# Sparse path: first-spike gather made unconditional, clearing reduced to the second gather buffer and rescheduled on ScalarE, address arithmetic and one PSUM evacuation adapted

A Trainium2 kernel in Tile, reviewed for correctness before it was run.

## The reference

~~~python
import numpy as np
import jax
import jax.numpy as jnp
def _softmax(x, axis=-1):
    return jax.nn.softmax(x, axis=axis)
def _gelu(x):
    return jax.nn.gelu(x, approximate=True)
def _silu(x):
    return jax.nn.silu(x)
def _sigmoid(x):
    return jax.nn.sigmoid(x)
def _layernorm(x, axis=-1, eps=1e-05):
    m = jnp.mean(x, axis=axis, keepdims=True)
    v = jnp.var(x, axis=axis, keepdims=True)
    return (x - m) / jnp.sqrt(v + eps)
def _scatter_add(tgt, idx, src, axis=0):
    return tgt.at[idx].add(src)
def _segment_sum(src, seg, n):
    return jax.ops.segment_sum(src, seg, n)
kernel_name = 'mk_adaln_ffn_d1_seqx_r4_637a3e'
def setup_inputs(seed: int=0):
    np.random.seed(seed)
    _w = jnp.asarray
    def _rec_inputs():
        import jax
        import jax.numpy as jnp
        _rk = jax.random.key(seed)
        x = -0.000125 + 0.9999 * jax.random.normal(jax.random.fold_in(_rk, 1), (32, 64, 256), jnp.float32)
        _lenS = 64 - jax.random.randint(jax.random.fold_in(_rk, 7), (32,), 0, max(1, 64 // 4) + 1, jnp.int32)
        _lenS2 = 64 - jax.random.randint(jax.random.fold_in(_rk, 8), (32,), 0, max(1, 64 // 4) + 1, jnp.int32)
        cond_1024 = jax.random.uniform(jax.random.fold_in(_rk, 11), (32, 256), jnp.float32, 0.0, 0.999927)
        return (x, cond_1024)
    x, cond_1024 = _rec_inputs()
    def _L0_cond_setup():
        import jax, jax.numpy as jnp
        import numpy as np
        DT = 0.001
        key = jax.random.key(seed)
        k1, k2 = jax.random.split(key)
        inputs = jax.random.normal(k1, (16, 512, 256), dtype=jnp.float32)
        initial_state = jax.random.uniform(k2, (16, 256), dtype=jnp.float32)
        return {'inputs': inputs, 'initial_state': initial_state}
    _L0_cond_all = _L0_cond_setup()
    _L0_cond_in = {k: v for k, v in _L0_cond_all.items() if k in ()}
    del _L0_cond_all
    def _L0_ffn_setup():
        import jax, jax.numpy as jnp
        import numpy as np
        HID, FFN, E, K = (256, 1024, 8, 2)
        CAP_FACTOR = 1.25
        key = jax.random.key(seed)
        k1, k2, k3, k4 = jax.random.split(key, 4)
        B, T = (4, 512)
        x = jax.random.normal(k1, (B, T, HID), dtype=jnp.float32)
        router_w = jax.random.normal(k2, (E, HID), dtype=jnp.float32) * 0.02
        w1 = jax.random.normal(k3, (E, HID, FFN), dtype=jnp.float32) * 0.02
        w2 = jax.random.normal(k4, (E, FFN, HID), dtype=jnp.float32) * 0.02
        return {'x': x, 'router_w': router_w, 'w1': w1, 'w2': w2}
    _L0_ffn_all = _L0_ffn_setup()
    _L0_ffn_in = {k: v for k, v in _L0_ffn_all.items() if k in ('router_w', 'w1', 'w2')}
    del _L0_ffn_all
    return {'x': x, 'cond_1024': cond_1024, 'L0_ffn_router_w': _L0_ffn_in['router_w'], 'L0_ffn_w1': _L0_ffn_in['w1'], 'L0_ffn_w2': _L0_ffn_in['w2']}
def reference(x, cond_1024, L0_ffn_router_w, L0_ffn_w1, L0_ffn_w2):
    import jax
    import jax.numpy as jnp
    def _L0_cond_ref(inputs, initial_state):
        import jax, jax.numpy as jnp
        import numpy as np
        DT = 0.001
        rates = jax.nn.relu(inputs) * DT
        c = initial_state[:, None, :] + jnp.cumsum(rates, axis=1)
        fl = jnp.floor(c)
        prev = jnp.concatenate([jnp.floor(initial_state)[:, None, :], fl[:, :-1, :]], axis=1)
        spikes = fl - prev
        return spikes / DT
    def _L0_ffn_ref(x, router_w, w1, w2):
        import jax, jax.numpy as jnp
        import numpy as np
        HID, FFN, E, K = (256, 1024, 8, 2)
        CAP_FACTOR = 1.25
        B, T, H = x.shape
        N = B * T
        x_flat = x.reshape(N, H)
        C = max(1, int(CAP_FACTOR * N / E * K))
        logits = x_flat @ router_w.T
        probs = jax.nn.softmax(logits, axis=-1)
        top_v, top_i = jax.lax.top_k(probs, K)
        top_v = top_v / jnp.sum(top_v, axis=-1, keepdims=True)
        out = jnp.zeros_like(x_flat)
        for k in range(K):
            eid = top_i[:, k]
            gate = top_v[:, k]
            onehot = jax.nn.one_hot(eid, E, dtype=jnp.int32)
            pos = jnp.take_along_axis(jnp.cumsum(onehot, axis=0), eid[:, None], axis=1)[:, 0] - 1
            keep = pos < C
            slot = jnp.where(keep, eid * C + pos, E * C)
            buf = jnp.zeros((E * C + 1, H), dtype=x.dtype).at[slot].add(x_flat * keep[:, None].astype(x.dtype))
            expert_in = buf[:E * C].reshape(E, C, H)
            h = jax.nn.gelu(jnp.einsum('ech,ehf->ecf', expert_in, w1), approximate=False)
            y = jnp.einsum('ecf,efh->ech', h, w2)
            tok = y.reshape(E * C, H)[jnp.minimum(slot, E * C - 1)]
            out = out + tok * (gate * keep.astype(x.dtype))[:, None]
        return out.reshape(B, T, H)
    x = x + _L0_ffn_ref(_L0_cond_ref(x, cond_1024), L0_ffn_router_w, L0_ffn_w1, L0_ffn_w2)
    return x
_drawn_inputs = setup_inputs
def setup_inputs(seed=0):
    import zlib
    import numpy as np
    out = dict(_drawn_inputs(seed))
    spreads = {}
    factors = {}
    for name, (base, spread) in spreads.items():
        noise = np.random.default_rng([zlib.crc32(name.encode()), seed]).standard_normal(out[name].shape)
        drawn = base * np.exp(spread * noise) if base else spread * noise
        out[name] = jnp.asarray(drawn.astype(out[name].dtype))
    for name, factor in factors.items():
        out[name] = (out[name] * factor).astype(out[name].dtype)
    return out
~~~

## The kernel before

This version passed the check below.

Parts that the change does not touch are left out, as marked.

~~~python
from contextlib import ExitStack
import concourse.bass as bass
import concourse.tile as tile
from concourse import mybir
from concourse._compat import with_exitstack
from concourse.masks import make_identity, make_upper_triangular
F32 = mybir.dt.float32
BF16 = mybir.dt.bfloat16
I32 = mybir.dt.int32
U32 = mybir.dt.uint32
AF = mybir.ActivationFunctionType
ALU = mybir.AluOpType
AX = mybir.AxisListType
PSUM = bass.MemoryType.PSUM
DT = 0.001
INV_DT = 999.99995
TINY = 2.0**-126
CAP_FACTOR = 1.25
def tiles_at_most(N, E, K):
    return (K * N + E * 127) // 128
@with_exitstack
def adaln_ffn_kernel(
# ... lines 23 to 30 left out
):
    nc = tc.nc
    P = 128
    B, T, H = x.shape
    E, _, FF = w1.shape
    N = B * T
    NB = N // P
    HC = H // P
    FC = FF // P
    WE = HC * FF
    assert WE == FC * H
    of = out.rearrange("b t h -> (b t) h")
    const = ctx.enter_context(tc.tile_pool(name="const", bufs=1))
    wpool = ctx.enter_context(tc.tile_pool(name="weights", bufs=1))
    dram = ctx.enter_context(tc.tile_pool(name="dram", bufs=1, space=bass.MemoryType.DRAM))
    cond_sb = const.tile([B, H], F32, name="cond_sb")
    nc.scalar.dma_start(cond_sb, cond)
    x_sb = const.tile([P, NB, H], F32, name="x_sb")
    def halves(ap, s):
        for r in range(2):
            there = ap[r * B // 2 : (r + 1) * B // 2].rearrange("s t h -> t s h")[:, s, :]
            yield there, x_sb[r * T : (r + 1) * T, s, :]
    for s in (slice(0, 2), slice(2, 4), slice(4, 8), slice(8, 12), slice(12, 16)):
        for there, here in halves(x, s):
            nc.sync.dma_start(here, there)
    rw_sb = const.tile([E, H], F32, name="rw_sb")
    nc.scalar.dma_start(rw_sb, router_w)
    w2_sb = wpool.tile([P, E * WE], F32, name="w2_sb")
    for e in range(E):
# ... lines 60 to 62 left out
        )
    for s in (slice(0, 8), slice(8, 16)):
        for there, here in halves(out, s):
            nc.sync.dma_start(there, here)
    spk_dram = dram.tile([N, H], F32, name="spk_dram")
    y_dram = dram.tile([tiles_at_most(N, E, 2) * P, H], F32, name="y_dram")
    shape = (B, T, H, E, FF)
    bad_i = const.tile([P, 1], I32, name="bad_i")
    sparse(tc, x_sb, cond_sb, rw_sb, w1.rearrange("e h f -> (e h) f"), w2_sb, of, bad_i, shape)
    bad = nc.values_load(
        bad_i[0:1, 0:1],
        min_val=0,
        max_val=16 * P,
        skip_runtime_bounds_check_because="it is a count of flags, at most 16 in a partition",
    )
    with tc.If(bad > 0):
        general(tc, x, x_sb, cond_sb, rw_sb, w1, w2_sb, out, spk_dram, y_dram, shape)
SB = 32
RE = 64
@with_exitstack
def sparse(ctx, tc, x_sb, cond_sb, rw_sb, w1r, w2_sb, of, bad_i, shape):
    nc = tc.nc
    P = 128
    B, T, H, E, FF = shape
    K = 2
    N = B * T
    NB = N // P
    HC = H // P
    FC = FF // P
    WE = HC * FF
    CAP = max(1, int(CAP_FACTOR * N / E * K))
    JT = NB * SB // P
    BT = NB // JT
    U = E // 2
    FAR = 4096.0
    assert E * H <= FAR
    sc = ctx.enter_context(tc.tile_pool(name="sc", bufs=1))
    warm = sc.tile([P, 4], F32, name="warm")
    nc.vector.memset(warm, 0.0)
    nc.scalar.activation(warm, warm, AF.Sqrt)
    busy = sc.tile([P, 512], BF16, name="busy")
    nc.vector.memset(busy, 0.0)
    selc = sc.tile([3 * B, B], BF16, name="selc")
    selt = sc.tile([3 * B, B, T], BF16, name="selt")
    nc.gpsimd.memset(selc, 0.0)
    def diagonal(ap, base, value):
        nc.gpsimd.affine_select(
            out=ap,
            in_=ap,
            compare_op=ALU.not_equal,
            fill=value,
            base=base,
            pattern=[[-1, ap.shape[1]]],
            channel_multiplier=1,
# ... lines 117 to 119 left out
    trib = sc.tile([P, T], F32, name="trib")
    nc.gpsimd.memset(trib, 1.0)
    for r in range(2):
        nc.gpsimd.affine_select(
# ... lines 124 to 126 left out
            fill=0.0,
            base=0,
            pattern=[[1, T]],
            channel_multiplier=-1,
        )
    for q in range(4):
        s = slice(q * B // 4, (q + 1) * B // 4)
        spread = nc.vector.tensor_copy(selt[:, s, :], selc[:, s].unsqueeze(2).to_broadcast([3 * B, B // 4, T]))
    dm = sc.tile([P, P], BF16, name="dm")
    dmt = sc.tile([P, P], BF16, name="dmt")
    nc.gpsimd.memset(dm, 0.0)
    nc.gpsimd.memset(dmt, 0.0)
    for j in range(P // T):
        s = slice(j * T, (j + 1) * T)
        diagonal(dm[s, s], 0, 1.0)
        diagonal(dm[s, s], 1, -1.0)
        diagonal(dmt[s, s], 0, 1.0)
        diagonal(dmt[s, s], -1, -1.0)
    ident = sc.tile([P, P], F32, name="ident")
    make_identity(nc, ident)
    tri = sc.tile([P, P], BF16, name="tri")
    make_upper_triangular(nc, tri)
    ones = sc.tile([P, P], BF16, name="ones")
    nc.gpsimd.memset(ones, 1.0)
    def iota(out, pattern, base=0, channel_multiplier=0):
        nc.gpsimd.iota(
            out,
            pattern=pattern,
            base=base,
            channel_multiplier=channel_multiplier,
            allow_small_or_imprecise_dtypes=True,
        )
    iota_s = sc.tile([P, SB, BT], BF16, name="iota_s")
    iota(iota_s, [[1, SB], [0, BT]], base=1)
    iota_r = sc.tile([P, RE, JT], BF16, name="iota_r")
    iota(iota_r, [[1, RE], [0, JT]], base=1)
    iota_f = sc.tile([P, RE, JT], F32, name="iota_f")
    iota(iota_f, [[1, RE], [0, JT]], base=1)
    place = sc.tile([P, 1], BF16, name="place")
    iota(place, [[1, 1]], channel_multiplier=1)
    blk = sc.tile([P, JT], F32, name="blk")
    blk_i = sc.tile([P, JT], I32, name="blk_i")
    nc.gpsimd.iota(blk_i, pattern=[[0, JT]], base=0, channel_multiplier=1)
    blk_j = sc.tile([P, JT], F32, name="blk_j")
    iota(blk_j, [[BT, JT]])
    half = sc.tile([P, 2], F32, name="half")
    nc.gpsimd.memset(half, 0.0)
    for d in range(2):
        nc.gpsimd.memset(half[d * RE : (d + 1) * RE, d : d + 1], 1.0)
    w1_row = sc.tile([P, U], F32, name="w1_row")
    for d in range(2):
        iota(w1_row[d * RE : (d + 1) * RE, :], [[2 * H, U]], base=d * H + int(FAR))
    cols = sc.tile([P, HC, 4], BF16, name="cols")
    hid = sc.tile([P, HC], I32, name="hid")
    nc.gpsimd.iota(hid, pattern=[[P, HC]], base=0, channel_multiplier=1)
    nc.gpsimd.memset(cols[:, :, 0], 1.0)
    nc.gpsimd.tensor_copy(cols[:, :, 1], hid)
    hsq = sc.tile([P, HC], I32, name="hsq")
    nc.gpsimd.tensor_tensor(hsq, hid, hid, ALU.mult)
    srank = sc.tile([P, 1], I32, name="srank")
    turn = sc.tile([P, 1], F32, name="turn")
    turn_r = sc.tile([P, SB, BT], F32, name="turn_r")
    iota(turn_r, [[1, SB], [SB, BT]])
    trs = sc.tile([P, P], BF16, name="trs")
    def rest_of_constants():
        nc.vector.tensor_scalar(hid, hsq, 8, None, ALU.logical_shift_right)
        nc.vector.tensor_copy(cols[:, :, 2], hid)
# ... lines 194 to 201 left out
    gp = ctx.enter_context(tc.tile_pool(name="gp", bufs=1))
    w1g = gp.tile([P, U, 2, FF], F32, name="w1g")
    def clear(u):
        for k in range(2):
            nc.scalar.copy(w1g[:, u, k, :], warm[:, 0:1].to_broadcast([P, FF]))
    hit = sc.tile([P, U, 2, RE, JT], BF16, name="hit")
    gate = sc.tile([P, U], F32, name="gate")
    same = sc.tile([P, U, P], F32, name="same")
    use = sc.tile([P, U], F32, name="use")
    idx_s = sc.tile([P, U], U32, name="idx_s")
    def pieces(out3, of, tmp):
        nc.vector.tensor_copy(out3[0], of)
        nc.vector.tensor_tensor(tmp, of, out3[0], ALU.subtract)
        nc.vector.tensor_copy(out3[1], tmp)
        nc.vector.tensor_tensor(tmp, tmp, out3[1], ALU.subtract)
        return nc.vector.tensor_copy(out3[2], tmp)
    big = ctx.enter_context(tc.tile_pool(name="big", bufs=1))
    with ExitStack() as s1:
        work = s1.enter_context(tc.tile_pool(name="work", bufs=6))
        ps_m = s1.enter_context(tc.tile_pool(name="ps_m", bufs=2, space=PSUM))
        ps_s = s1.enter_context(tc.tile_pool(name="ps_s", bufs=2, space=PSUM))
        s0 = ExitStack()
        ps_c = s0.enter_context(tc.tile_pool(name="ps_c", bufs=4, space=PSUM))
        def small(name, cols):
            t = ps_s.tile([P, 512], F32, tag="small", name=name)
            return t[:, :cols]
        def spin(n):
            for _ in range(n):
                spin_ps = ps_m.tile([P, 512], F32, tag="mid", name="spin_ps")
                nc.tensor.matmul(spin_ps, busy[:, :P], busy, start=True, stop=True)
        spin(8)
        con = big.tile([3 * B, H], BF16, name="con")
        ctmp = big.tile([B, H], F32, name="ctmp")
        with tc.issue_after(spread.ins):
            split = pieces([con[c * B : (c + 1) * B, :] for c in range(3)], cond_sb, ctmp)
        ge = big.tile([P, NB, H], BF16, name="ge")
        sums = big.tile([P, NB], BF16, name="sums")
        nb = P // T
        for g in range(NB // 2):
            rel = work.tile([P, 2, H], F32, name="rel")
            made = nc.scalar.activation(rel, x_sb[:, 2 * g : 2 * g + 2, :], AF.Relu, scale=DT)
            cs = [ps_c.tile([P, 512], F32, name="cs")[:, :H] for _ in range(2)]
            for r in range(2):
                i = g + r * NB // 2
                nc.tensor.matmul(
# ... lines 247 to 249 left out
                    start=True,
                    stop=False,
                )
            for r in range(2):
                for c in range(2):
                    summed = nc.tensor.matmul(
                        cs[r][c * T : (c + 1) * T, :],
                        trib[r * T : (r + 1) * T, :],
                        rel[r * T : (r + 1) * T, c, :],
                        start=False,
                        stop=True,
                    )
# ... lines 262 to 269 left out
        ps_s2 = s1.enter_context(tc.tile_pool(name="ps_s2", bufs=4, space=PSUM))
        def later(name, cols):
            t = ps_s2.tile([P, 512], F32, tag="later", name=name)
            return t[:, :cols]
        with tc.issue_after(made.ins):
            clear(0)
        C = 3 * E + 4
        rwt = big.tile([P, HC, E], F32, name="rwt")
        rtmp = big.tile([P, HC, E], F32, name="rtmp")
        rwc = big.tile([P, HC, C], BF16, name="rwc")
        tp = small("rwt_ps", HC * E).rearrange("p (c e) -> p c e", e=E)
        with tc.issue_after(first_half[1].ins):
            for c in range(HC):
                nc.tensor.transpose(tp[:, c, :], rw_sb[:, c * P : (c + 1) * P], ident[:E, :E])
        with tc.issue_after(first_half[0].ins):
            nc.vector.tensor_scalar(rwt, tp, INV_DT, None, ALU.mult)
            pieces([rwc[:, :, c * E : (c + 1) * E] for c in range(3)], rwt, rtmp)
# ... lines 287 to 290 left out
        live = big.tile([P, NB], BF16, name="live")
# ... lines 292 to 294 left out
        rk = big.tile([P, NB], BF16, name="rk")
        nc.vector.tensor_tensor(rk, rank, live, ALU.mult)
        sel = big.tile([P, JT, SB, BT], BF16, name="sel")
        nc.vector.tensor_tensor(
            sel,
            rk.rearrange("p (j q) -> p j q", q=BT).unsqueeze(2).to_broadcast([P, JT, SB, BT]),
            iota_s.unsqueeze(1).to_broadcast([P, JT, SB, BT]),
            ALU.is_equal,
        )
        seld = big.tile([P, JT, SB, BT], BF16, name="seld")
        for d in range(2):
            s = slice(d * JT // 2, (d + 1) * JT // 2)
            sd_ps = ps_m.tile([P, JT // 2 * P], F32, tag="mid", name=f"sd_ps{d}")
            nc.tensor.matmul(sd_ps, dmt, sel[:, s].rearrange("p j s q -> p (j s q)"), start=True, stop=True)
            copy = nc.vector.tensor_copy if d == 0 else nc.scalar.copy
            copy(seld[:, s].rearrange("p j s q -> p (j s q)"), sd_ps)
        spt = big.tile([P, JT, HC, P], BF16, name="spt")
        for j in range(JT):
            sp_ps = ps_m.tile([P, HC, SB, BT], F32, tag="mid", name=f"sp_ps{j}")
            for c in range(HC):
                for q in range(BT):
# ... lines 316 to 321 left out
                    )
            copy = nc.vector.tensor_copy if j % 2 == 0 else nc.scalar.copy
            copied = copy(spt[:, j].rearrange("p c s -> p (c s)"), sp_ps.rearrange("p c s q -> p (c s q)"))
        def bc(ap, n):
            return ap.unsqueeze(2).to_broadcast([P, ap.shape[1], n])
        lg_ps = later("lg_ps", JT * C).rearrange("p (j c) -> p j c", c=C)
        for j in range(JT):
# ... lines 329 to 345 left out
        empty = big.tile([P, JT], F32, name="empty")
        lg = big.tile([P, JT, E], F32, name="lg")
        best = big.tile([P, JT, 8], F32, name="best")
        two = big.tile([P, K, JT], F32, name="two")
        oh = big.tile([P, K, JT, E], BF16, name="oh")
# ... lines 351 to 356 left out
        nc.vector.scalar_tensor_tensor(
            two,
            empty.unsqueeze(1).to_broadcast([P, K, JT]),
            1e30,
            best[:, :, :K].rearrange("p j k -> p k j"),
# ... lines 362 to 364 left out
        nc.vector.tensor_tensor(
            oh,
            lg.unsqueeze(1).to_broadcast([P, K, JT, E]),
            two.unsqueeze(3).to_broadcast([P, K, JT, E]),
            ALU.is_equal,
        )
        cum_ps = later("cum_ps", K * JT * E).rearrange("p (k j e) -> p k j e", k=K, e=E)
        for k in range(K):
            nc.tensor.matmul(
# ... lines 374 to 376 left out
                start=True,
                stop=False,
            )
            for j in range(JT - 1):
                nc.tensor.matmul(
                    cum_ps[:, k, j + 1 :, :],
                    ones,
                    oh[:, k, j, :].unsqueeze(1).to_broadcast([P, JT - 1 - j, E]),
                    start=False,
                    stop=(k == 0 and j == JT - 2),
                )
            if k == 1:
                for j in range(JT):
                    nc.tensor.matmul(
                        cum_ps[:, k],
                        ones,
                        oh[:, 0, j, :].unsqueeze(1).to_broadcast([P, JT, E]),
                        start=False,
                        stop=(j == JT - 1),
                    )
        info = big.tile([P, JT, 6], BF16, name="info")
        dec = big.tile([P, 2, JT], F32, name="dec")
        sums_h = big.tile([P, JT, 4], F32, name="sums_h")
# ... lines 400 to 403 left out
        nc.vector.scalar_tensor_tensor(dec[:, 0], dec[:, 0], 2.0, dec[:, 1], ALU.mult, ALU.subtract)
        nc.vector.tensor_scalar(dec[:, 0], dec[:, 0], 0.0, None, ALU.max)
        root = nc.scalar.activation(dec[:, 0], dec[:, 0], AF.Sqrt)
        with tc.issue_after(root.ins):
            for u in range(1, U):
                clear(u)
        nc.vector.tensor_tensor(info[:, :, 0], dec[:, 0], s1c, ALU.add)
        nc.vector.scalar_tensor_tensor(info[:, :, 1], s1c, 2.0, info[:, :, 0], ALU.mult, ALU.subtract)
        nc.gpsimd.memset(info[:, :, 2], 1.0)
# ... lines 413 to 415 left out
        row2 = big.tile([P, K, JT, E], F32, name="row2")
        row = big.tile([P, U, 2, JT], BF16, name="row")
# ... lines 418 to 423 left out
        )
        ri_ps = later("ri_ps", U * 6).rearrange("p (u c) -> p u c", c=6)
        idx = big.tile([P, U, 2], U32, name="idx")
        at = big.tile([P, U, 2], F32, name="at")
        def slots_to_rows(u, j):
            return hit[:, u, :, :, j].rearrange("p d r -> p (d r)")
        def addresses(s, n):
            nc.vector.scalar_tensor_tensor(
                at[:, s], ri_ps[:, s, 0:2], 0.5, bc(w1_row[:, s], 2), ALU.mult, ALU.add
            )
            return nc.vector.scalar_tensor_tensor(
                idx[:, s], ri_ps[:, s, 2:4], -FAR, at[:, s], ALU.mult, ALU.add
            )
        for u in range(U):
            struck = nc.vector.tensor_tensor(
                hit[:, u],
                row[:, u].unsqueeze(2).to_broadcast([P, 2, RE, JT]),
                (iota_r if u < 2 else iota_f).unsqueeze(1).to_broadcast([P, 2, RE, JT]),
                ALU.is_equal,
            )
            if u > 1:
                tc.add_manual_dep(
                    struck.ins,
                    placed.ins.name,
                    mybir.DependencyInfo(mybir.DependencyClass.NoSync, mybir.DependencyReason.DATA),
                    reason="the first addresses go first",
                )
            for j in range(JT):
                told = nc.tensor.matmul(
                    ri_ps[:, u, :], slots_to_rows(u, j), info[:, j, :], start=(j == 0), stop=(j == JT - 1)
                )
            if u == 1:
                placed = addresses(slice(0, 1), 1)
        placed = addresses(slice(1, U), U - 1)
        for u in range(U):
            for k in range(2):
                nc.gpsimd.indirect_dma_start(
                    out=w1g[:, u, k, :],
                    out_offset=None,
                    in_=w1r,
                    in_offset=bass.IndirectOffsetOnAxis(ap=idx[:, u, k : k + 1], axis=0),
                    bounds_check=E * H - 1,
                    oob_is_err=False,
                )
        s1.enter_context(tc.issue_after(placed.ins))
        g1 = big.tile([P, JT], F32, name="g1")
        g0 = big.tile([P, JT], F32, name="g0")
        gap = big.tile([P, JT], F32, name="gap")
        nc.vector.tensor_tensor(gap, best[:, :, 1], best[:, :, 0], ALU.subtract)
        with tc.issue_after(root.ins):
            nc.scalar.activation(g1, gap, AF.Exp)
        nc.scalar.activation(warm, g1, AF.Gelu)
        nc.vector.tensor_scalar(g0, g1, 1.0, None, ALU.add)
        nc.vector.reciprocal(g0, g0)
        nc.vector.tensor_tensor(g1, g1, g0, ALU.mult)
        before = big.tile([P, JT], F32, name="before")
        tok = big.tile([P, JT], F32, name="tok")
# ... lines 481 to 486 left out
        pos = big.tile([P, K, JT], F32, name="pos")
        for k in range(K):
            nc.vector.tensor_tensor(pos[:, k, :], cum_ps[:, k, :, k], before, ALU.add)
        nc.vector.tensor_tensor(pos[:, 1, :], pos[:, 1, :], t0_ps[:, 1:2].to_broadcast([P, JT]), ALU.subtract)
        g = big.tile([P, K, JT, E], F32, name="g")
        for k, gk in enumerate((g0, g1)):
            nc.vector.tensor_tensor(g[:, k], oh[:, k], bc(gk, E), ALU.mult)
            nc.vector.scalar_tensor_tensor(
                g[:, k, :, k], pos[:, k, :], float(CAP), g[:, k, :, k], ALU.is_le, ALU.mult
            )
        gsum = big.tile([P, JT, E], F32, name="gsum")
        nc.vector.tensor_tensor(gsum, g[:, 0], g[:, 1], ALU.add)
        gpc = big.tile([P, JT, E, 3], BF16, name="gpc")
# ... lines 500 to 510 left out
        gd = big.tile([P, U, 2], F32, name="gd")
# ... lines 512 to 514 left out
        same_ps = ps_m.tile([P, U, P], F32, tag="mid", name="same_ps")
        for u in range(U):
            for j in range(JT):
                h_uj = slots_to_rows(u, j)
                with tc.issue_after(told.ins):
                    alike = nc.tensor.matmul(same_ps[:, u, :], h_uj, h_uj, start=(j == 0), stop=(j == JT - 1))
        with tc.issue_after(alike.ins):
            spin(12)
        nc.scalar.copy(same, same_ps)
        ri = big.tile([P, U, 6], F32, name="ri")
        nc.vector.tensor_copy(ri, ri_ps)
    with ExitStack() as s2:
        fw = s2.enter_context(tc.tile_pool(name="fw", bufs=2))
        ps_ht = s2.enter_context(tc.tile_pool(name="ps_ht", bufs=3, space=PSUM))
        ps_e = s2.enter_context(tc.tile_pool(name="ps_e", bufs=1, space=PSUM))
        ps_y = s2.enter_context(tc.tile_pool(name="ps_y", bufs=2, space=PSUM))
        def hidden(u):
            h = fw.tile([P, FF], F32, name="h")
            for f in range(FF // 512):
                s = slice(f * 512, (f + 1) * 512)
                summed = nc.vector.tensor_tensor(w1g[:, u, 0, s], w1g[:, u, 0, s], w1g[:, u, 1, s], ALU.add)
                nc.scalar.activation(h[:, s], w1g[:, u, 0, s], AF.Gelu, scale=INV_DT)
            return h, summed
        def turn(u, h):
            ht = fw.tile([P, FC, P], F32, name="ht")
            for f in range(FF // 512):
                ht_ps = ps_ht.tile([P, 4, P], F32, name="ht_ps")
                for q in range(4):
                    nc.tensor.transpose(ht_ps[:, q, :], h[:, (4 * f + q) * P : (4 * f + q + 1) * P], ident)
                if f == 0:
                    copied = nc.vector.tensor_copy(ht[:, 4 * f : 4 * f + 4, :], ht_ps)
                else:
                    turned = nc.scalar.copy(ht[:, 4 * f : 4 * f + 4, :], ht_ps)
            g = slice(u * NB // U, (u + 1) * NB // U)
            junk = fw.tile([P, NB // U * H], BF16, name="junk")
            with tc.issue_after(turned.ins):
                nc.scalar.activation(
                    junk,
# ... lines 553 to 556 left out
                )
            return ht, copied
        def second(u, ht, y_ps, qs):
            for q in qs:
                for d in range(2):
                    w = (2 * u + d) * WE + q * H
                    nc.tensor.matmul(
                        y_ps[d * RE : (d + 1) * RE, :],
                        ht[:, q, d * RE : (d + 1) * RE],
                        w2_sb[:, w : w + H],
                        start=(q == 0),
                        stop=(q == FC - 1),
                    )
        def gated(u, y_ps):
            y = fw.tile([P, H], F32, name="y")
            nc.vector.tensor_scalar(y, y_ps, gate[:, u : u + 1], None, ALU.mult)
            return y
        def give(u, y):
            o_ps = ps_y.tile([P, H], F32, name="o_ps")
            nc.tensor.matmul(o_ps, same[:, u, :], y, start=True, stop=True)
            o = fw.tile([P, H], F32, name="o")
            nc.vector.tensor_scalar(o, o_ps, use[:, u : u + 1], None, ALU.mult)
# ... lines 579 to 585 left out
        xlim = big.tile([P, 1], F32, name="xlim")
        nc.gpsimd.memset(xlim, -0.9 / (T * DT))
        xhigh = big.tile([P, U], F32, name="xhigh")
        ht, copied = turn(0, hidden(0)[0])
        with tc.issue_after(copied.ins):
            h, summed = hidden(1)
        late = ExitStack()
        late.enter_context(tc.issue_after(summed.ins))
        twice = big.tile([P, U], F32, name="twice")
        nc.vector.tensor_reduce(twice, same[:, :, :RE], AX.X, ALU.add)
        nc.vector.tensor_scalar(twice, twice, half[:, 1:2], None, ALU.mult)
        nc.vector.tensor_tensor(use, ri[:, :, 2], twice, ALU.subtract)
        dead = big.tile([P, 2], BF16, name="dead")
        nc.vector.tensor_scalar(dead, live[:, 0:2], -1.0, 1.0, ALU.mult, ALU.add)
        dr_ps = ps_e.tile([P, 2], F32, tag="e", name="dr_ps")
        nc.tensor.matmul(dr_ps, tri, dead, start=True, stop=True)
        drk = big.tile([P, 2], BF16, name="drk")
        nc.vector.tensor_tensor(drk, dr_ps, dead, ALU.mult)
        dsel = big.tile([P, 2, RE], BF16, name="dsel")
        nc.vector.tensor_tensor(
            dsel,
            drk.unsqueeze(2).to_broadcast([P, 2, RE]),
            iota_r[:, :, 0].unsqueeze(1).to_broadcast([P, 2, RE]),
            ALU.is_equal,
        )
        dt_ps = ps_e.tile([P, 1], F32, tag="e", name="dt_ps")
        nc.tensor.matmul(dt_ps, dsel.rearrange("p d r -> p (d r)"), place, start=True, stop=True)
        dtok = big.tile([P, 1], F32, name="dtok")
        nc.vector.scalar_tensor_tensor(dtok, half[:, 1:2], float(P), dt_ps, ALU.mult, ALU.add)
        rtok = big.tile([P, U], F32, name="rtok")
# ... lines 616 to 619 left out
        flag = big.tile([P, 10], BF16, name="flag")
        nc.gpsimd.memset(flag, 0.0)
        worst = big.tile([P, 8], F32, name="worst")
        def check(n, op, value, col, parts=P):
            nc.vector.tensor_scalar(
                flag[:parts, n : n + 1], worst[:parts, col : col + 1], value, None, op
# ... lines 626 to 634 left out
        nc.vector.tensor_reduce(worst[:, 5:6], row2, AX.XYZ, ALU.max)
        check(5, ALU.is_gt, float(RE), 5)
        cnt = big.tile([P, JT, E], F32, name="cnt")
        nc.vector.tensor_tensor(cnt, oh[:, 0], oh[:, 1], ALU.add)
        red = big.tile([P, JT], F32, name="red")
        nc.vector.tensor_reduce(red, cnt, AX.X, ALU.add)
        nc.vector.tensor_reduce(worst[:, 6:7], red, AX.X, ALU.max)
        check(6, ALU.is_gt, 2.5, 6)
        nc.vector.tensor_reduce(worst[:, 7:8], gap, AX.X, ALU.min)
        check(7, ALU.is_lt, -60.0, 7)
        late.close()
        done = None
        for u in range(U):
            y_ps = ps_y.tile([P, H], F32, name="y_ps")
# ... lines 649 to 661 left out
        bad_ps = ps_e.tile([P, 10], F32, tag="e", name="bad_ps")
        nc.tensor.matmul(bad_ps, ones, flag, start=True, stop=True)
        nbad = big.tile([P, 1], F32, name="nbad")
# ... lines 665 to 667 left out
def general(ctx, tc, x, x_sb, cond_sb, rw_sb, w1, w2_sb, out, spk_dram, y_dram, shape):
    nc = tc.nc
    P = 128
    B, T, H, E, FF = shape
    K = 2
    N = B * T
    NB = N // P
    HC = H // P
    FC = FF // P
    WE = HC * FF
    CAP = max(1, int(CAP_FACTOR * N / E * K))
    NT = tiles_at_most(N, E, K)
    MAXT = -(-min(K * CAP, N) // P)
    GB = 4
    NG = NB // GB
    BG = GB * P // T
    of = out.rearrange("b t h -> (b t) h").rearrange("(i p) h -> p i h", p=P)
    gc = ctx.enter_context(tc.tile_pool(name="gc", bufs=1))
    nc.sync.dma_start(x_sb, x.rearrange("b t h -> (b t) h").rearrange("(i p) h -> p i h", p=P))
    w1_sb = gc.tile([P, E * WE], F32, name="w1_sb")
# ... lines 688 to 692 left out
    ident = gc.tile([P, P], F32, name="ident")
    make_identity(nc, ident)
    tri = gc.tile([P, P], F32, name="tri")
    make_upper_triangular(nc, tri)
    trib = gc.tile([P, P], F32, name="trib")
# ... lines 698 to 700 left out
    ones = gc.tile([P, P], F32, name="ones")
    nc.gpsimd.memset(ones, 1.0)
    def iota_f(name, shape, pattern, base=0, channel_multiplier=0):
        t_i = gc.tile(shape, I32, name=name + "_i")
        nc.gpsimd.iota(t_i, pattern=pattern, base=base, channel_multiplier=channel_multiplier)
        t_f = gc.tile(shape, F32, name=name)
        nc.vector.tensor_copy(t_f, t_i)
        return t_f
    iota_p = iota_f("iota_p", [P, P], [[1, P]])
    iota_t = iota_f("iota_t", [P, NT], [[1, NT]])
    iota_x = iota_f("iota_x", [P, MAXT], [[P, MAXT]])
    tok_id = iota_f("tok_id", [P, NB], [[P, NB]], channel_multiplier=1)
    rev_e = iota_f("rev_e", [P, E], [[-1, E]], base=E)
    slot_u = gc.tile([P, K, NB], U32, name="slot_u")
    gate = gc.tile([P, K, NB], F32, name="gate")
    idx_u = gc.tile([P, NT], U32, name="idx_u")
    off_i = gc.tile([P, NT], I32, name="off_i")
    with ExitStack() as s1:
        big = s1.enter_context(tc.tile_pool(name="big", bufs=1))
        work = s1.enter_context(tc.tile_pool(name="work", bufs=2))
        ps_c = s1.enter_context(tc.tile_pool(name="ps_c", bufs=2, space=PSUM))
        ps_t = s1.enter_context(tc.tile_pool(name="ps_t", bufs=2, space=PSUM))
        ps_1 = s1.enter_context(tc.tile_pool(name="ps_1", bufs=1, space=PSUM))
        initT = big.tile([P, HC, B], F32, name="initT")
        rwT = big.tile([P, HC, E], F32, name="rwT")
        for c in range(HC):
            tp = ps_t.tile([P, 512], F32, tag="tp", name=f"tpi{c}")
            nc.tensor.transpose(tp[:, :B], cond_sb[:B, c * P : (c + 1) * P], ident[:B, :B])
            nc.vector.tensor_copy(initT[:, c, :], tp[:, :B])
            tp = ps_t.tile([P, 512], F32, tag="tp", name=f"tpr{c}")
            nc.tensor.transpose(tp[:, :E], rw_sb[:, c * P : (c + 1) * P], ident[:E, :E])
            nc.vector.tensor_copy(rwT[:, c, :], tp[:, :E])
        lg_ps = ps_1.tile([P, NB, E], F32, name="lg_ps")
        for g in range(NG):
            rates = work.tile([P, GB, H], F32, name="rates")
# ... lines 736 to 738 left out
            spk = work.tile([P, HC, GB * P], F32, name="spk")
            for c in range(HC):
                cs = ps_c.tile([P, BG, T], F32, name="cs")
# ... lines 742 to 751 left out
                acc = work.tile([P, BG, T + 1], F32, name="acc")
                nc.vector.tensor_copy(acc[:, :, 0:1], ini)
                nc.vector.tensor_tensor(acc[:, :, 1:], cs, ini.to_broadcast([P, BG, T]), ALU.add)
                rnd = work.tile([P, BG, T + 1], I32, name="rnd")
                nc.vector.tensor_copy(rnd, acc)
                above = work.tile([P, BG, T + 1], F32, name="above")
# ... lines 758 to 767 left out
            spt = work.tile([P, GB, H], F32, name="spt")
            for i in range(GB):
# ... lines 770 to 777 left out
                tp = ps_t.tile([P, 512], F32, tag="tp", name=f"tps{g}_{i}")
                for c in range(HC):
                    nc.tensor.transpose(
                        tp[:, c * P : (c + 1) * P], spk[:, c, i * P : (i + 1) * P], ident
                    )
                nc.scalar.copy(spt[:, i, :], tp[:, :H])
            nc.scalar.dma_start(
                spk_dram[g * GB * P : (g + 1) * GB * P, :].rearrange("(i p) h -> p i h", p=P), spt
            )
        def bc(ap, n):
            return ap.unsqueeze(2).to_broadcast([P, ap.shape[1], n])
        pr = big.tile([P, NB, E], F32, name="pr")
        red = big.tile([P, NB], F32, name="red")
        nc.vector.tensor_reduce(red, lg_ps, AX.X, ALU.max)
        nc.vector.tensor_tensor(pr, lg_ps, bc(red, E), ALU.subtract)
        nc.scalar.activation(pr, pr, AF.Exp)
        nc.vector.tensor_reduce(red, pr, AX.X, ALU.add)
        nc.vector.reciprocal(red, red)
        nc.vector.tensor_tensor(pr, pr, bc(red, E), ALU.mult)
        prf = pr.rearrange("p b e -> p (b e)")
        nc.vector.scalar_tensor_tensor(prf, prf, TINY, prf, ALU.is_ge, ALU.mult)
        oh = big.tile([P, K, NB, E], F32, name="oh")
        top = big.tile([P, K, NB], F32, name="top")
        tmp = big.tile([P, NB, E], F32, name="tmp")
        rev_bc = rev_e.unsqueeze(1).to_broadcast([P, NB, E])
        for k in range(K):
            nc.vector.tensor_reduce(top[:, k, :], pr, AX.X, ALU.max)
            nc.vector.tensor_tensor(tmp, pr, bc(top[:, k, :], E), ALU.is_equal)
            nc.vector.tensor_tensor(tmp, tmp, rev_bc, ALU.mult)
            nc.vector.tensor_reduce(red, tmp, AX.X, ALU.max)
            nc.vector.tensor_tensor(oh[:, k], tmp, bc(red, E), ALU.is_equal)
            if k < K - 1:
                ohf = oh[:, k].rearrange("p b e -> p (b e)")
                nc.vector.scalar_tensor_tensor(prf, ohf, -2.0, prf, ALU.mult, ALU.add)
        nc.vector.tensor_tensor(red, top[:, 0, :], top[:, 1, :], ALU.add)
        nc.vector.reciprocal(red, red)
        nc.vector.tensor_tensor(top, top, red.unsqueeze(1).to_broadcast([P, K, NB]), ALU.mult)
        ohf = oh.rearrange("p k b e -> p (k b e)")
        cum_ps = ps_1.tile([P, K * NB * E], F32, name="cum_ps")
        nc.tensor.matmul(cum_ps, tri, ohf, start=True, stop=True)
        tot_ps = ps_1.tile([P, K, NB, E], F32, name="tot_ps")
# ... lines 819 to 821 left out
        tot = big.tile([P, K, NB, E], F32, name="tot")
# ... lines 823 to 825 left out
        while d < NB:
            nxt = big.tile([P, K, NB, E], F32, name=f"sums{d}")
# ... lines 828 to 831 left out
        pos = big.tile([P, K, NB, E], F32, name="pos")
# ... lines 833 to 836 left out
        place = big.tile([P, K * NB], F32, name="place")
        nc.vector.tensor_reduce(place, pos.rearrange("p k b e -> p (k b) e"), AX.X, ALU.add)
        keep = big.tile([P, K * NB], F32, name="keep")
# ... lines 840 to 843 left out
        kept = big.tile([P, K, E], F32, name="kept")
        nc.vector.tensor_scalar(kept, sums[:, :, NB - 1, :], float(CAP), None, ALU.min)
        rows = big.tile([P, E], F32, name="rows")
        nc.vector.tensor_tensor(rows, kept[:, 0, :], kept[:, 1, :], ALU.add)
        over = big.tile([P, E, MAXT], F32, name="over")
        nc.vector.tensor_tensor(
            over, bc(rows, MAXT), iota_x.unsqueeze(1).to_broadcast([P, E, MAXT]), ALU.is_gt
        )
        ntile = big.tile([P, E], F32, name="ntile")
# ... lines 853 to 855 left out
        while d < E:
            nxt = big.tile([P, E], F32, name=f"ends{d}")
# ... lines 858 to 860 left out
        base = big.tile([P, K, E], F32, name="base")
        nc.vector.tensor_tensor(base[:, 0, :], ends, ntile, ALU.subtract)
        nc.vector.tensor_scalar(base[:, 0, :], base[:, 0, :], float(P), None, ALU.mult)
        nc.vector.tensor_tensor(base[:, 1, :], base[:, 0, :], kept[:, 0, :], ALU.add)
        past = big.tile([P, NT, E], F32, name="past")
# ... lines 866 to 868 left out
        texp = big.tile([P, NT], F32, name="texp")
# ... lines 870 to 875 left out
        slot = big.tile([P, K * NB], F32, name="slot")
# ... lines 877 to 881 left out
        part_i = big.tile([P, K * NB], I32, name="part_i")
        nc.vector.tensor_scalar(part_i, slot_f.bitcast(I32), P - 1, None, ALU.bitwise_and)
        part = big.tile([P, K * NB], F32, name="part")
        nc.vector.tensor_copy(part, part_i)
        tl = big.tile([P, K * NB], F32, name="tl")
# ... lines 887 to 890 left out
        hit = big.tile([P, K * NB, NT], F32, name="hit")
# ... lines 892 to 894 left out
        idx_ps = ps_1.tile([P, NT], F32, name="idx_ps")
        for j in range(K * NB):
            i = j % NB
            sel = work.tile([P, P], F32, name="sel")
# ... lines 899 to 905 left out
    with ExitStack() as s2:
        xp = s2.enter_context(tc.tile_pool(name="xp", bufs=4))
        hp = s2.enter_context(tc.tile_pool(name="hp", bufs=2))
        yp = s2.enter_context(tc.tile_pool(name="yp", bufs=3))
        ps_x = s2.enter_context(tc.tile_pool(name="ps_x", bufs=1, space=PSUM))
        ps_h = s2.enter_context(tc.tile_pool(name="ps_h", bufs=3, space=PSUM))
        ps_ht = s2.enter_context(tc.tile_pool(name="ps_ht", bufs=2, space=PSUM))
        ps_y = s2.enter_context(tc.tile_pool(name="ps_y", bufs=2, space=PSUM))
        def first(t):
            xg = xp.tile([P, H], F32, name="xg")
# ... lines 916 to 928 left out
            xt_ps = ps_x.tile([P, HC, P], F32, name="xt_ps")
            for c in range(HC):
                nc.tensor.transpose(xt_ps[:, c, :], xg[:, c * P : (c + 1) * P], ident)
            xt = xp.tile([P, HC, P], F32, name="xt")
            nc.vector.tensor_copy(xt, xt_ps)
            h = hp.tile([P, FF], F32, name="h")
            for f in range(FF // 512):
                h_ps = ps_h.tile([P, 512], F32, name="h_ps")
# ... lines 937 to 946 left out
        def second(t, off, h):
            ht = hp.tile([P, FC, P], F32, name="ht")
            for f in range(FF // 512):
                ht_ps = ps_ht.tile([P, 4, P], F32, name="ht_ps")
# ... lines 951 to 954 left out
            y_ps = ps_y.tile([P, H], F32, name="y_ps")
# ... lines 956 to 963 left out
            y = yp.tile([P, H], F32, name="y")
# ... lines 965 to 973 left out
    with tc.tile_pool(name="op", bufs=4) as op:
        for i in range(NB):
            acc = x_sb[:, i, :]
            for k in range(K):
                yk = op.tile([P, H], F32, tag=f"yk{k}", name=f"yk{k}_{i}")
# ... lines 979 to 984 left out
                res = op.tile([P, H], F32, tag=f"res{k}", name=f"res{k}_{i}")
# ... lines 986 to 990 left out
_INS = ["x", "cond_1024", "L0_ffn_router_w", "L0_ffn_w1", "L0_ffn_w2"]
_OUTS = [((32, 64, 256), "float32")]
def kernel(**inputs):
# ... lines 994 to 1000 left out
    for name in _INS:
        a = _np.ascontiguousarray(inputs[name])
        arrays[f"in_{name}_dram"] = a
        args.append(nc.dram_tensor(f"in_{name}_dram", a.shape, _mybir.dt.from_np(a.dtype), kind="ExternalInput").ap())
    for i, (shape, dtype) in enumerate(_OUTS):
        dt = _mybir.dt.from_np(_np.dtype(dtype))
        args.append(nc.dram_tensor(f"out_{i}_dram", shape, dt, kind="ExternalOutput").ap())
# ... lines 1008 to 1013 left out
~~~

## The change

The sparse path gathers up to two rows of `w1` per routed token and adds them in place of a dense first matmul. The change gives every slot row a valid first address, so that gather needs neither a bounds check nor a cleared destination; only the second buffer `w1g[:, u, 1, :]` still has to be zero where a token has one spike. That halves the clearing work, and the clears for units 1 to 3 move behind the Exp activation, with the Gelu table warm-up behind them. The evacuation of `same_ps` moves from ScalarE to VectorE to free ScalarE.

~~~diff
--- before.py
+++ after.py
@@ -99,8 +99,10 @@
     sc = ctx.enter_context(tc.tile_pool(name="sc", bufs=1))
     warm = sc.tile([P, 4], F32, name="warm")
     nc.vector.memset(warm, 0.0)
     nc.scalar.activation(warm, warm, AF.Sqrt)
+    zero = sc.tile([P, 1], F32, name="zero")
+    nc.vector.memset(zero, 0.0)
     busy = sc.tile([P, 512], BF16, name="busy")
     nc.vector.memset(busy, 0.0)
     selc = sc.tile([3 * B, B], BF16, name="selc")
     selt = sc.tile([3 * B, B, T], BF16, name="selt")
@@ -172,11 +174,11 @@
     half = sc.tile([P, 2], F32, name="half")
     nc.gpsimd.memset(half, 0.0)
     for d in range(2):
         nc.gpsimd.memset(half[d * RE : (d + 1) * RE, d : d + 1], 1.0)
-    w1_row = sc.tile([P, U], F32, name="w1_row")
+    w1_row = sc.tile([P, U, 2], F32, name="w1_row")
     for d in range(2):
-        iota(w1_row[d * RE : (d + 1) * RE, :], [[2 * H, U]], base=d * H + int(FAR))
+        iota(w1_row[d * RE : (d + 1) * RE], [[2 * H, U], [int(FAR), 2]], base=d * H)
     cols = sc.tile([P, HC, 4], BF16, name="cols")
     hid = sc.tile([P, HC], I32, name="hid")
     nc.gpsimd.iota(hid, pattern=[[P, HC]], base=0, channel_multiplier=1)
     nc.gpsimd.memset(cols[:, :, 0], 1.0)
@@ -201,10 +203,9 @@
         nc.vector.tensor_scalar(trs, turn_r.rearrange("p s q -> p (s q)"), turn, None, ALU.is_ge)
     gp = ctx.enter_context(tc.tile_pool(name="gp", bufs=1))
     w1g = gp.tile([P, U, 2, FF], F32, name="w1g")
     def clear(u):
-        for k in range(2):
-            nc.scalar.copy(w1g[:, u, k, :], warm[:, 0:1].to_broadcast([P, FF]))
+        return nc.scalar.copy(w1g[:, u, 1, :], zero[:, 0:1].to_broadcast([P, FF]))
     hit = sc.tile([P, U, 2, RE, JT], BF16, name="hit")
     gate = sc.tile([P, U], F32, name="gate")
     same = sc.tile([P, U, P], F32, name="same")
     use = sc.tile([P, U], F32, name="use")
@@ -403,11 +404,8 @@
         nc.vector.tensor_tensor(dec[:, 1], s1c, s1c, ALU.mult)
         nc.vector.scalar_tensor_tensor(dec[:, 0], dec[:, 0], 2.0, dec[:, 1], ALU.mult, ALU.subtract)
         nc.vector.tensor_scalar(dec[:, 0], dec[:, 0], 0.0, None, ALU.max)
         root = nc.scalar.activation(dec[:, 0], dec[:, 0], AF.Sqrt)
-        with tc.issue_after(root.ins):
-            for u in range(1, U):
-                clear(u)
         nc.vector.tensor_tensor(info[:, :, 0], dec[:, 0], s1c, ALU.add)
         nc.vector.scalar_tensor_tensor(info[:, :, 1], s1c, 2.0, info[:, :, 0], ALU.mult, ALU.subtract)
         nc.gpsimd.memset(info[:, :, 2], 1.0)
         nc.vector.tensor_scalar(info[:, :, 3], sums_h[:, :, 0], 1.5, None, ALU.is_ge)
@@ -423,17 +421,20 @@
             ALU.add,
         )
         ri_ps = later("ri_ps", U * 6).rearrange("p (u c) -> p u c", c=6)
         idx = big.tile([P, U, 2], U32, name="idx")
-        at = big.tile([P, U, 2], F32, name="at")
+        at = big.tile([P, U], F32, name="at")
         def slots_to_rows(u, j):
             return hit[:, u, :, :, j].rearrange("p d r -> p (d r)")
-        def addresses(s, n):
+        def addresses(s):
             nc.vector.scalar_tensor_tensor(
-                at[:, s], ri_ps[:, s, 0:2], 0.5, bc(w1_row[:, s], 2), ALU.mult, ALU.add
+                idx[:, s, 0], ri_ps[:, s, 0], 0.5, w1_row[:, s, 0], ALU.mult, ALU.add
+            )
+            nc.vector.scalar_tensor_tensor(
+                at[:, s], ri_ps[:, s, 1], 0.5, w1_row[:, s, 1], ALU.mult, ALU.add
             )
             return nc.vector.scalar_tensor_tensor(
-                idx[:, s], ri_ps[:, s, 2:4], -FAR, at[:, s], ALU.mult, ALU.add
+                idx[:, s, 1], ri_ps[:, s, 3], -FAR, at[:, s], ALU.mult, ALU.add
             )
         for u in range(U):
             struck = nc.vector.tensor_tensor(
                 hit[:, u],
@@ -452,28 +453,32 @@
                 told = nc.tensor.matmul(
                     ri_ps[:, u, :], slots_to_rows(u, j), info[:, j, :], start=(j == 0), stop=(j == JT - 1)
                 )
             if u == 1:
-                placed = addresses(slice(0, 1), 1)
-        placed = addresses(slice(1, U), U - 1)
+                placed = addresses(slice(0, 1))
+        placed = addresses(slice(1, U))
         for u in range(U):
             for k in range(2):
                 nc.gpsimd.indirect_dma_start(
                     out=w1g[:, u, k, :],
                     out_offset=None,
                     in_=w1r,
                     in_offset=bass.IndirectOffsetOnAxis(ap=idx[:, u, k : k + 1], axis=0),
-                    bounds_check=E * H - 1,
-                    oob_is_err=False,
+                    bounds_check=E * H - 1 if k == 1 else None,
+                    oob_is_err=k == 0,
                 )
         s1.enter_context(tc.issue_after(placed.ins))
         g1 = big.tile([P, JT], F32, name="g1")
         g0 = big.tile([P, JT], F32, name="g0")
         gap = big.tile([P, JT], F32, name="gap")
         nc.vector.tensor_tensor(gap, best[:, :, 1], best[:, :, 0], ALU.subtract)
         with tc.issue_after(root.ins):
-            nc.scalar.activation(g1, gap, AF.Exp)
-        nc.scalar.activation(warm, g1, AF.Gelu)
+            risen = nc.scalar.activation(g1, gap, AF.Exp)
+        with tc.issue_after(risen.ins):
+            for u in range(1, U):
+                cleared = clear(u)
+        with tc.issue_after(cleared.ins):
+            nc.scalar.activation(warm, g1, AF.Gelu)
         nc.vector.tensor_scalar(g0, g1, 1.0, None, ALU.add)
         nc.vector.reciprocal(g0, g0)
         nc.vector.tensor_tensor(g1, g1, g0, ALU.mult)
         before = big.tile([P, JT], F32, name="before")
@@ -519,9 +524,9 @@
                 with tc.issue_after(told.ins):
                     alike = nc.tensor.matmul(same_ps[:, u, :], h_uj, h_uj, start=(j == 0), stop=(j == JT - 1))
         with tc.issue_after(alike.ins):
             spin(12)
-        nc.scalar.copy(same, same_ps)
+        nc.vector.tensor_copy(same, same_ps)
         ri = big.tile([P, U, 6], F32, name="ri")
         nc.vector.tensor_copy(ri, ri_ps)
     with ExitStack() as s2:
         fw = s2.enter_context(tc.tile_pool(name="fw", bufs=2))
~~~

## The check

The check is the build for the chip, then a run in the instruction-level simulator with its race detector on. The run must end, and the outputs must be finite and agree with the reference within bounds. The ways it can end:

A. it passes
B. a data race: two accesses to the same memory (SBUF, PSUM or DRAM) that nothing orders, a PSUM bank conflict among them
C. a semaphore race: a wait that different increments can meet, or an increment or clear that is not ordered with a wait and can change what the wait sees
D. deadlock or hang: instructions wait on each other for ever, whether the build finds the cycle, the simulator stops, or the run times out
E. NaN or inf turns up in an output or on the way
F. wrong values: finite, but they differ from the reference by more than the check allows
G. a read of memory that was never written or still holds another tile's data, or an access out of bounds
H. the build refuses the kernel: no space, an operand or instruction that the hardware rules do not allow, or a check of the builder such as low-precision accumulation
I. the chip stops the program with an error

## The review, before the run

**Order of writes to `w1g[:, u, 1, :]` (least trusted place).** The writers are `clear(u)` on ScalarE and the `k == 1` indirect DMA. The reader is `hidden(u)`: `w1g[:, u, 0, s] + w1g[:, u, 1, s]`.

The gather skips rows whose index is out of bounds, so the zeros must land first and the gathered rows second. Tile derives the write-after-write edge from the order in which the code issues the two.

- Unit 0: `clear(0)` is issued under `issue_after(made.ins)`, long before the gathers. This is right.
- Units 1 to 3, old code: the clears stood after `root`, ahead of the gather loop. This was right.
- Units 1 to 3, new code: `for u in range(1, U): cleared = clear(u)` stands after `risen`, and `risen` stands below the whole `indirect_dma_start` loop.

The edge for units 1 to 3 is therefore reversed. Each clear waits for its own gather and then writes zero over all 128 partitions of `w1g[:, u, 1, :]`. `issue_after(risen.ins)` adds only a ScalarE ordering edge and cannot undo the tracked dependency. `hidden(u)` comes later still and reads zeros. Everything is synchronised and initialised, so neither the race detector nor the NaN fill has anything to report.

**Does the data expose it?** The mean rate sum over 64 steps is about 0.399 * 64 * 0.001 = 0.0255. Over 32 * 256 states that is about 209 spikes in 2048 tokens, or 0.1 per token. About 10 tokens should carry two spikes.

Each picks two of eight experts, and only experts 0 and 1 belong to unit 0. Nearly every such token loses a second row in at least one expert.

One `w1` row scaled by `INV_DT` has entries near 1000 * 0.02 = 20. After Gelu and `w2` the output is several units in size. The lost row changes outputs by a similar amount, over some thousands of elements. The flags compare quantities such as spike sums and row counts; no visible check inspects `w1g`, so nothing shown would send the run to `general`.

**First gather without bounds check.** `w1_row[..., 0]` is `d*H + u*2*H`. An empty row has `ri_ps` 0, so its address is the expert's row 0, at most 3*512 + 256 = 1792. A filled row adds at most 255, giving 2047 = `E * H - 1`, which is in range. A token with three spikes could exceed this in the last expert. About 0.3 such tokens are expected, so a small risk remains.

**Uncleared `w1g[:, u, 0, :]`.** All 128 partitions are now written by the gather. Empty rows hold finite weights. Their gate comes from the same `hit` product and should be 0, and `same` and `use` are 0 as well. Safe.

**Second address.** `w1_row[..., 1]` adds 4096, and `ri_ps[:, s, 3]` times `-FAR` removes it when there are two spikes. This matches the old formula. All values are exact in fp32.

**Shapes.** `idx[:, s, 0]`, `ri_ps[:, s, 0]` and `w1_row[:, s, 0]` are all `[P, n]`. Each instruction has one PSUM input. The iota pattern `[[512, 4], [4096, 2]]` matches `[64, U, 2]`. Safe.

**`zero` and `warm`.** `zero` has one memset and later readers only. The Gelu that overwrites `warm` no longer concerns the clears. Safe.

**`same` on VectorE.** This is an fp32 copy out of PSUM, ordered by Tile after the last `same_ps` matmul. Its readers in `give` and `twice` come later. Safe.

**Deadlock.** ScalarE now waits on gathers before the Gelu warm-up. The gathers need VectorE addresses and, from ScalarE, only work issued earlier, such as `root`. All edges point forward, so there is no cycle; the cost is time.

**Space.** `zero` adds 4 bytes of data per partition, `w1_row` grows by 16 and `at` shrinks by 16. No PSUM change.

Chances: A 5%, B 1%, C 1%, D 2%, E 1%, F 86%, G 2%, H 2%, I 0%.

Forecast: F

## The result

The version gave wrong values.

~~~text
output 0 (32, 64, 256): relative error 1.908e-01 (under 2e-2 is asked for); farthest at (16, 56, 126): 3.364853620529175 for -25.35897445678711
~~~

## The repair

A later version passed the same check. Against the failing version:

~~~diff
--- before.py
+++ after.py
@@ -414,18 +414,28 @@
         row2 = big.tile([P, K, JT, E], F32, name="row2")
         row = big.tile([P, U, 2, JT], BF16, name="row")
         nc.vector.tensor_tensor(row2, cum_ps, oh, ALU.mult)
         nc.vector.tensor_tensor(
             row.rearrange("p u d j -> p (u d) j"),
             row2[:, 0].rearrange("p j e -> p e j"),
             row2[:, 1].rearrange("p j e -> p e j"),
             ALU.add,
         )
+        g1 = big.tile([P, JT], F32, name="g1")
+        gap = big.tile([P, JT], F32, name="gap")
+        nc.vector.tensor_tensor(gap, best[:, :, 1], best[:, :, 0], ALU.subtract)
+        with tc.issue_after(root.ins):
+            risen = nc.scalar.activation(g1, gap, AF.Exp)
+        with tc.issue_after(risen.ins):
+            for u in range(1, U):
+                cleared = clear(u)
+        with tc.issue_after(cleared.ins):
+            nc.scalar.activation(warm, g1, AF.Gelu)
         ri_ps = later("ri_ps", U * 6).rearrange("p (u c) -> p u c", c=6)
         idx = big.tile([P, U, 2], U32, name="idx")
         at = big.tile([P, U], F32, name="at")
         def slots_to_rows(u, j):
             return hit[:, u, :, :, j].rearrange("p d r -> p (d r)")
         def addresses(s):
             nc.vector.scalar_tensor_tensor(
                 idx[:, s, 0], ri_ps[:, s, 0], 0.5, w1_row[:, s, 0], ALU.mult, ALU.add
             )
@@ -457,33 +467,23 @@
                 placed = addresses(slice(0, 1))
         placed = addresses(slice(1, U))
         for u in range(U):
             for k in range(2):
                 nc.gpsimd.indirect_dma_start(
                     out=w1g[:, u, k, :],
                     out_offset=None,
                     in_=w1r,
                     in_offset=bass.IndirectOffsetOnAxis(ap=idx[:, u, k : k + 1], axis=0),
-                    bounds_check=E * H - 1 if k == 1 else None,
-                    oob_is_err=k == 0,
+                    bounds_check=E * H - 1,
+                    oob_is_err=False,
                 )
         s1.enter_context(tc.issue_after(placed.ins))
-        g1 = big.tile([P, JT], F32, name="g1")
         g0 = big.tile([P, JT], F32, name="g0")
-        gap = big.tile([P, JT], F32, name="gap")
-        nc.vector.tensor_tensor(gap, best[:, :, 1], best[:, :, 0], ALU.subtract)
-        with tc.issue_after(root.ins):
-            risen = nc.scalar.activation(g1, gap, AF.Exp)
-        with tc.issue_after(risen.ins):
-            for u in range(1, U):
-                cleared = clear(u)
-        with tc.issue_after(cleared.ins):
-            nc.scalar.activation(warm, g1, AF.Gelu)
         nc.vector.tensor_scalar(g0, g1, 1.0, None, ALU.add)
         nc.vector.reciprocal(g0, g0)
         nc.vector.tensor_tensor(g1, g1, g0, ALU.mult)
         before = big.tile([P, JT], F32, name="before")
         tok = big.tile([P, JT], F32, name="tok")
         nc.vector.scalar_tensor_tensor(tok, blk, float(P), tok_ps, ALU.mult, ALU.add)
         nc.vector.tensor_reduce(before, cum_ps[:, 0], AX.X, ALU.add)
         nc.vector.scalar_tensor_tensor(before, tok, 1.0, before, ALU.add, ALU.subtract)
         t0_ps = later("t0_ps", E)
~~~

## Which parts matter

Each of these was run through the same check:

- only the part of the repair at lines 423 to 423 (from `ri_ps = later("ri_ps", U * 6).rearrange("p (u c) -> p u c", c=6)`) of the failing version: gave wrong values, as before

## Why

**The fault.** Three places in the failing version make it together.

- `clear(u)` writes zeros over all 128 partitions of the second gather buffer: `nc.scalar.copy(w1g[:, u, 1, :], zero[:, 0:1].to_broadcast([P, FF]))`.
- The gather loop with `nc.gpsimd.indirect_dma_start(` and `out=w1g[:, u, k, :]` writes the same buffer for `k == 1`. It skips rows whose index is above `E * H - 1`.
- The loop `for u in range(1, U): cleared = clear(u)` now stands below the gather loop. Before the change it stood above.

Dependencies between two writers of one tile follow code order. For units 1 to 3 the order is therefore gather, then clear, then the add in `hidden(u)`. The block `with tc.issue_after(risen.ins):` only places the clears behind the Exp on ScalarE; it does not put them ahead of the gathers. Unit 0 is unharmed, because `clear(0)` still comes early, under `issue_after(made.ins)`.

**From there to the message.** A token with one spike is unaffected, since its second row is skipped and should be zero. A token with two spikes loses its second `w1` row in every expert of units 1 to 3. Every access is ordered and every byte written, so the result is finite and simply wrong.

The size fits:

- About 0.102 spikes per token gives some 10 tokens of 2048 with two spikes.
- One `w1` row times `INV_DT` has entries of spread 20. Dropping one of two rows changes the hidden values by about 13 rms.
- Through `w2` (spread 0.02, 1024 terms) this is about 8 per output before gating, and 6 to 8 after it where both experts lie in units 1 to 3. The reported gap of 28.7 is a tail value among at most some 2,500 such elements.
- If the tool's relative error is a ratio of norms, the mean squares are roughly 0.23 for the error and 8 for the output. That gives about 0.17, beside the reported 1.908e-01.

**The repair.** It moves the block from `g1 = big.tile([P, JT], F32, name="g1")` to the Gelu warm-up above `ri_ps`, hence above the gather loop. The order is again clear, gather, add. This cures the fault.

The insertion alone was run and still gave wrong values. That fits: with only the insertion, the old block stays below the gathers, and its clears are still the last writers. The removal below `placed.ins` is the other half of the move. Removal alone was not run; as printed it would leave `g1` undefined and units 1 to 3 uncleared.

**What else the repair touches.** It restores `bounds_check=E * H - 1` and `oob_is_err=False` for `k == 0`. For one or two spikes that address is at most 1792 + 255 = 2047, so the check changes nothing there. For a token with three spikes, whose half sum can pass 255, it would skip an address above 2047, but the repaired version does not clear that row of the first buffer either.

The rest of the change stays in the passing version and is cleared by it: the split `w1_row`, the new `addresses`, the uncleared `w1g[:, u, 0, :]`, `zero`, and `same` on VectorE.

**Not settled.** The move without the restored bounds check was not run. The runs therefore do not separate those two; the arithmetic does. The spike count of the token at (16, 56, 126) is not shown.

## On a chip

It would do the same harm on a chip, though no chip run is shown: the code orders gather, then clear, then add, so the second rows are zeroed and the output is wrong with nothing to report it. This rests on the kernel's code and on the Trainium skill's DMA page ("DMA: Bandwidth & Descriptors"), by which a DMA's data has landed once its full semaphore count has arrived; a clear that waits for that count overwrites landed data every time.

## The review in hindsight

The review was right in cause and letter. The deciding step was to list the two writers of `w1g[:, u, 1, :]` and compare their places in the code before and after: the old clears stood "ahead of the gather loop", while the new ones stand after `risen`, and "`risen` stands below the whole `indirect_dma_start` loop".

Two further steps made the forecast firm. It saw that `issue_after(risen.ins)` "adds only a ScalarE ordering edge and cannot undo the tracked dependency". It also asked whether the data exposes the fault, and found about 10 two-spike tokens with errors of several units. The first spoke against a race report, the second against a pass.

Its safe list also held: the new address arithmetic, the uncleared first buffer and the VectorE copy all remain in the version that passes. It did not turn its numbers into an error relative to the whole output, and the bound of 2e-2 is printed only with the result; this did not affect the outcome.

## What to carry to other kernels

When an initialising write such as a clear is moved, find every other writer of the same bytes and check that the clear still stands ahead of them in the code. Where a framework derives dependencies from code order, moving a clear below a partial write such as a gather that skips rows reverses the edge: the result is fully ordered and finite, but the data is gone. An added issue-order hint on one engine does not restore the old order. Adding a second, earlier clear does not help while the late one remains, as the run of the insertion alone shows.
